# A change to a kernel

A Trainium2 kernel in Tile for eight cores. Each change is traced through the code before it is run; then its result is given, and at the end why.

## The inputs

From the reference program:

~~~python
kernel_name = 'mk_flamingo_gated_d1_seqx_r8_df9345'
~~~

The reference program's inputs, by name, type and shape, before any split over the cores:

~~~text
x: bfloat16 [8, 256, 128]
ctx_1024: bfloat16 [8, 256, 128]
g_xattn: bfloat16 [1]
g_ffn: bfloat16 [1]
L0_xattn_Wq: bfloat16 [128, 128]
L0_xattn_bq: bfloat16 [128]
L0_xattn_Wk: bfloat16 [128, 128]
L0_xattn_bk: bfloat16 [128]
L0_xattn_Wv: bfloat16 [128, 128]
L0_xattn_bv: bfloat16 [128]
L0_xattn_Er: bfloat16 [256, 8]
L0_ffn_gate_w: bfloat16 [15, 128]
L0_ffn_fc1_w: bfloat16 [15, 256, 128]
L0_ffn_fc1_b: bfloat16 [15, 256]
L0_ffn_geglu_mult: bfloat16 [15, 128]
L0_ffn_fc2_w: bfloat16 [15, 128, 128]
L0_ffn_fc2_b: bfloat16 [15, 128]
L0_ffn_s_fc1_w: bfloat16 [512, 128]
L0_ffn_s_fc1_b: bfloat16 [512]
L0_ffn_s_geglu_mult: bfloat16 [256]
L0_ffn_s_fc2_w: bfloat16 [128, 256]
L0_ffn_s_fc2_b: bfloat16 [128]
~~~

## The kernel

This version passes the check below.

~~~python
import concourse.bass as bass
from concourse import bass_isa, mybir
BF = mybir.dt.bfloat16
F32 = mybir.dt.float32
I32 = mybir.dt.int32
U32 = mybir.dt.uint32
ACT = mybir.ActivationFunctionType
ALU = mybir.AluOpType
AX = mybir.AxisListType
C0 = 4
IPW = 140
BIG = -3.0e38
SCALE = 8.0 ** -0.5
ALL8 = ("core_a", "core_b", "hbm")
def input_shard_spec():
    return {
        "x": (ALL8, None, None),
        "ctx_1024": (ALL8, None, None),
        "L0_ffn_s_fc1_w": (ALL8, None),
        "L0_ffn_s_fc1_b": (ALL8,),
        "L0_ffn_fc2_w": (None, ALL8, None),
        "L0_ffn_s_fc2_w": (ALL8, None),
    }
def kernel(tc, ins, outs):
    nc = tc.nc
    ET = mybir.EngineType
    with (
        tc.sbuf_pool(name="sb", bufs=1) as sb,
        tc.sbuf_pool(name="wk", bufs=3) as wk,
        tc.psum_pool(name="ps", bufs=2) as ps,
        tc.manual_schedule(engines={ET.PE, ET.Activation, ET.DVE, ET.Pool, ET.SP}),
    ):
        _body(nc, tc, ins, outs[0], sb, wk, ps)
def _body(nc, tc, ins, out, sb, wk, ps):
    def T(shape, name, dt=BF):
        return sb.tile(shape, dt, name=name)
    def mtile(shape, dt, name):
        return ps.tile(shape, dt, name=name, tag="m")
    x_sb = T([128, 2, 128], "x_sb")
    ctx_sb = T([128, 2, 128], "ctx_sb")
    ipad = T([128, IPW], "ipad")
    wqkv = T([128, 3, 128], "wqkv")
    wq2 = T([128, 128], "wq2")
    bk = T([128, 1], "bk")
    er = T([128, 2, 8], "er")
    m4 = T([128, 4], "m4")
    m16 = T([128, 16], "m16")
    mask1t = T([128, 16, 32], "mask1")
    ErS = T([128, 3, 384], "ErS")
    gx = T([128, 2], "gx")
    bv_bc = T([128, 128], "bv_bc")
    w1n = T([128, 4, 128], "w1n")
    wsn = T([64, 128], "wsn")
    w2n = T([120, 2, 128], "w2n")
    w2sn = T([16, 2, 128], "w2sn")
    slA = T([128, 64], "slA")
    slB = T([128, 784], "slB")
    GA = T([128, 8, 64], "GA")
    GB = T([128, 8, 784], "GB")
    mu = T([17, 128], "mu")
    gwn = T([16, 128], "gwn")
    fb = T([128, 5, 128], "fb")
    wz = T([128, 256], "wz")
    eps = T([128, 1], "eps", F32)
    xh = T([128, 2, 128], "xh")
    erz = T([128, 2, 544], "erz")
    xT = T([128, 264], "xT")
    V1 = T([128, 2, 16, 9], "V1")
    xh2 = T([128, 2, 128], "xh2")
    comb = T([128, 2, 5, 128], "comb")
    W1 = [T([128, 16, 32], f"W1_{i}") for i in range(8)]
    W2 = [T([128, 16, 11, 4], f"W2_{i}") for i in range(2)]
    PTa = T([128, 16, 256], "PTa")
    PTb = T([128, 16, 256], "PTb")
    qT = T([128, 256], "qT")
    kT = T([128, 256], "kT")
    cT = T([128, 256], "cT")
    wT = T([128, 3, 128], "wT")
    wqR = T([128, 16, 4, 8], "wqR")
    x1 = T([128, 2, 128], "x1", F32)
    xb = T([128, 2, 128], "xb", F32)
    def zero(eng, ap):
        eng.memset(ap.bitcast(U32), 0)
    zero(nc.gpsimd, ipad[:])
    nc.gpsimd.affine_select(out=ipad[:], in_=ipad[:], pattern=[[-1, IPW]], compare_op=ALU.not_equal, fill=1.0,
                            base=C0, channel_multiplier=1)
    zero(nc.gpsimd, fb[:].rearrange("p a b -> p (a b)"))
    nc.scalar.preload_act_table_set("natural_log_exp_and_others")
    nc.sync.dma_start(x_sb[:], ins["x"][0].rearrange("(p b) d -> p b d", b=2))
    nc.scalar.dma_start(er[:], ins["L0_xattn_Er"][:, :].rearrange("(b p) d -> p b d", p=128))
    nc.sync.dma_start(wqkv[:, 0, :], ins["L0_xattn_Wq"][:, :])
    with nc.allow_non_contiguous_dma(reason="bias columns"):
        nc.scalar.dma_start(wq2[:, 127:128], ins["L0_xattn_bq"][:].rearrange("(p o) -> p o", o=1))
    nc.sync.dma_start(ctx_sb[:], ins["ctx_1024"][0].rearrange("(p b) d -> p b d", b=2))
    nc.scalar.dma_start(wqkv[:, 1, :], ins["L0_xattn_Wk"][:, :])
    nc.sync.dma_start(wqkv[:, 2, :], ins["L0_xattn_Wv"][:, :])
    with nc.allow_non_contiguous_dma(reason="bias columns"):
        nc.sync.dma_start(bk[:], ins["L0_xattn_bk"][:].rearrange("(p o) -> p o", o=1))
    nc.sync.dma_start(wsn[:], ins["L0_ffn_s_fc1_w"][:, :])
    nc.sync.dma_start(w2n[:], ins["L0_ffn_fc2_w"][:, :, :].rearrange("e d f -> (e d) f").rearrange("(k p) f -> p k f", p=120))
    blk = (nc.sync.partition_id() * 15) // 4
    nc.sync.dma_start(w1n[:], ins["L0_ffn_fc1_w"][:, :, :].rearrange("e f d -> (e f) d")[bass.ds(blk * 128, 512), :]
                      .rearrange("(j p) d -> p j d", p=128))
    nc.sync.dma_start(slB[127:128, 0:512],
                      ins["L0_ffn_fc1_b"][:, :].rearrange("(o e) f -> o (e f)", o=1)[:, bass.ds(blk * 128, 512)])
    nc.sync.dma_start(w2sn[:], ins["L0_ffn_s_fc2_w"][:, :].rearrange("d (u f) -> d u f", u=2))
    nc.sync.dma_start(slA[127:128, :], ins["L0_ffn_s_fc1_b"][:].rearrange("(o f) -> o f", o=1))
    nc.sync.dma_start(mu[0:2, :], ins["L0_ffn_s_geglu_mult"][:].rearrange("(t p) -> t p", p=128))
    nc.sync.dma_start(mu[2:17, :], ins["L0_ffn_geglu_mult"][:, :])
    nc.sync.dma_start(gwn[0:15, :], ins["L0_ffn_gate_w"][:, :])
    nc.sync.dma_start(gx[:, 0:1], ins["g_xattn"][:].partition_broadcast(128))
    nc.sync.dma_start(gx[:, 1:2], ins["g_ffn"][:].partition_broadcast(128))
    for q in range(3):
        nc.sync.dma_start(fb[32 * q:32 * q + 1, :, :], ins["L0_ffn_fc2_b"][5 * q:5 * q + 5, :].rearrange("(o e) d -> o e d", o=1))
    nc.sync.dma_start(fb[96:97, 0, :], ins["L0_ffn_s_fc2_b"][:].rearrange("(o d) -> o d", o=1))
    nc.sync.dma_start(bv_bc[:], ins["L0_xattn_bv"][:].partition_broadcast(128))
    ident = ipad[:, C0:C0 + 128]
    mask1 = mask1t[:]
    zero(nc.vector, wz[:])
    zero(nc.vector, erz[:].rearrange("p a b -> p (a b)"))
    nc.vector.memset(eps[:], 1e-5)
    nc.vector.memset(xh[:, :, 127:128], 1.0)
    zero(nc.vector, xT[:, 256:264])
    with nc.allow_low_precision("sums of zeros and one 1"):
        nc.vector.tensor_reduce(m4[:], ident.rearrange("p (s i d) -> p i s d", s=4, i=4), AX.XY, ALU.add)
        nc.vector.tensor_reduce(m16[:], ident.rearrange("p (h d) -> p h d", d=8), AX.X, ALU.add)
    nc.vector.tensor_copy(mask1, m16[:].unsqueeze(2).to_broadcast([128, 16, 32]))
    zero(nc.gpsimd, ErS[:].rearrange("p a b -> p (a b)"))
    nc.gpsimd.affine_select(out=ErS[96:128, :, 256:384], in_=ErS[96:128, :, 256:384], pattern=[[0, 3], [-1, 128]],
                            compare_op=ALU.is_ge, fill=BIG, base=-1, channel_multiplier=1)
    for f in range(2):
        nc.gpsimd.tensor_copy(W2[f][96:128], ident[96:128, 96:100].unsqueeze(1).unsqueeze(1).to_broadcast([32, 16, 11, 4]))
    nc.gpsimd.memset(V1[:, :, :, 8:9], 1.0)
    zero(nc.gpsimd, PTb[:, :, 0:128])
    bk32 = T([128, 1], "bk32", F32)
    nc.gpsimd.tensor_copy(bk32[:], bk[:])
    nc.gpsimd.memset(xh2[:, :, 126:128], 1.0)
    zero(nc.gpsimd, comb[:].rearrange("p a b c -> p (a b c)"))
    nc.gpsimd.memset(comb[:, :, 0, 96:97], 1.0)
    def stile(shape, name, dt=F32):
        return ps.tile(shape, dt, name=name, tag="S", bufs=4)
    S0 = stile([128, 512], "S0")
    wp0 = stile([128, 256], "wp0")
    def spin(n):
        for _ in range(n):
            nc.tensor.matmul(wp0[:], wz[:, 0:128], wz[:], start=True, stop=True)
    spin(12)
    def stats(src):
        mv = wk.tile([128, 2, 2], F32, name="mv")
        st = wk.tile([128, 2, 6], F32, name="st")
        for b in range(2):
            nc.vector.bn_stats(st[:, b, :], src[:, b, :])
        for b in range(2):
            nc.vector.bn_aggr(mv[:, b, :], st[:, b, :])
        rs = wk.tile([128, 2], F32, name="rs")
        nc.scalar.activation(rs[:], mv[:, :, 1], ACT.Ln, bias=eps[:])
        nc.scalar.activation(rs[:], rs[:], ACT.Exp, scale=-0.5)
        return mv, rs
    def normed(src, dst, mv, rs, eng1=nc.vector):
        for b in range(2):
            (eng1 if b else nc.vector).tensor_scalar(
                dst[:, b, 0:127], src[:, b, 0:127], mv[:, b, 0:1], rs[:, b:b + 1], ALU.subtract, ALU.mult)
    mv1, rs1 = stats(x_sb)
    for b in range(2):
        nc.vector.tensor_copy(
            erz[:, b, :].rearrange("p (i c) -> p i c", c=136)[:, :, 0:128].rearrange(
                "p i (s e) -> p i s e", e=32)[:, :, 0:3, 0:8],
            er[:, b, :].unsqueeze(1).unsqueeze(1).to_broadcast([128, 4, 3, 8]))
    def e_mm(b):
        for i in range(4):
            nc.tensor.matmul(S0[:, 128 * b:128 * b + 132], erz[:, b, 128 * i:128 * i + 128],
                             ipad[:, C0 - i:C0 - i + 132], start=(b == 0 and i == 0), stop=(b == 1 and i == 3),
                             skip_group_check=True)
    e_mm(0)
    nc.vector.tensor_scalar(wq2[:, 0:127], wqkv[:, 0, 0:127], wqkv[:, 0, 127:128], None, ALU.subtract)
    tq = mtile([128, 128], BF, "tq")
    nc.tensor.transpose(tq[:], wq2[:], ident)
    e_mm(1)
    normed(x_sb, xh, mv1, rs1)
    nc.scalar.copy(wT[:, 0, :], tq[:])
    nc.scalar.copy(wqR[:], tq[:].rearrange("p (h d) -> p h d", d=8).unsqueeze(2).to_broadcast([128, 16, 4, 8]))
    t1 = mtile([128, 2, 128], BF, "t1")
    for b in range(2):
        nc.tensor.transpose(t1[:, b, :], xh[:, b, :], ident)
    nc.vector.tensor_copy(xT[:, 0:256].rearrange("d (p b) -> d b p", b=2), t1[:])
    tc_ = stile([128, 2, 128], "tc_", BF)
    for i in range(2):
        nc.tensor.transpose(tc_[:, i, :], ctx_sb[:, i, :], ident)
    tk = stile([128, 128], "tk", BF)
    nc.tensor.transpose(tk[:], wqkv[:, 1, :], ident)
    nc.vector.tensor_copy(cT[:].rearrange("d (p b) -> d b p", b=2), tc_[:])
    nc.scalar.copy(wT[:, 1, :], tk[:])
    spin(1)
    for s in range(3):
        nc.scalar.copy(ErS[32 * s:32 * s + 32, s, 0:260], S0[32 * s:32 * s + 32, 0:260])
    q_ps = mtile([128, 256], F32, "q_ps")
    nc.tensor.matmul(q_ps[:], wT[:, 0, :], xT[:, 0:256], start=True, stop=True)
    nc.vector.tensor_copy(qT[:], q_ps[:])
    def rp_mm(f, hb):
        xv = xT[:, 132 * f:132 * f + 132].rearrange("p (k s i) -> p k s i", s=3, i=4)
        rp = ps.tile([128, 8, 11, 4], F32, name="rp", tag="r")
        for h in range(8):
            for s in range(3):
                nc.tensor.matmul(rp[32 * s:32 * s + 32, h, :, :],
                                 wqR[:, 8 * hb + h, :, :].rearrange("p a b -> p (a b)"),
                                 xv[:, :, s, :], start=True, stop=True)
        return rp
    def build_w2(f, hb, rp):
        nc.vector.tensor_tensor(
            W2[f][0:96, 8 * hb:8 * hb + 8, :, :], rp[0:96],
            m4[0:96].unsqueeze(1).unsqueeze(1).to_broadcast([96, 8, 11, 4]), ALU.mult)
    def build_w1(ic, eng=nc.vector):
        eng.tensor_tensor(
            W1[ic][:], qT[:, 32 * ic:32 * ic + 32].unsqueeze(1).to_broadcast([128, 16, 32]), mask1, ALU.mult)
    build_w1(0)
    rp = rp_mm(0, 0)
    build_w2(0, 0, rp)
    k_ps = mtile([128, 256], F32, "k_ps")
    nc.tensor.matmul(k_ps[:], wT[:, 1, :], cT[:], start=True, stop=True)
    nc.scalar.activation(kT[:], k_ps[:], ACT.Identity, bias=bk32[:])
    build_w1(1)
    rp = rp_mm(0, 1)
    build_w2(0, 1, rp)
    tv = mtile([128, 128], BF, "tv")
    nc.tensor.transpose(tv[:], wqkv[:, 2, :], ident)
    nc.scalar.copy(wT[:, 2, :], tv[:])
    def qk(ic, jb):
        S = stile([128, 16, 32], "S")
        nc.tensor.matmul(S[:], kT[:, 128 * jb:128 * jb + 128], W1[ic][:], start=True, stop=False,
                         skip_group_check=True)
        return S
    def rel(S, ic, jb):
        for gi in range(8):
            g = 8 * ic + gi
            s, slot = g % 3, g // 3
            c0 = 255 - 4 * g + 128 * jb
            nc.tensor.matmul(S[:, :, 4 * gi:4 * gi + 4], ErS[:, s, c0:c0 + 128],
                             W2[slot // 11][:, :, slot % 11, :], start=False,
                             stop=(gi == 7), skip_group_check=True)
    def rel_exp(S, ic, jb):
        rel(S, ic, jb)
        pt = PTa if jb == 0 else PTb
        nc.scalar.activation(pt[:, :, 32 * ic:32 * ic + 32], S[:], ACT.Exp, scale=SCALE)
    def scores(ic, jb):
        rel_exp(qk(ic, jb), ic, jb)
    S00 = qk(0, 0)
    v_ps = mtile([128, 2, 128], F32, "v_ps")
    for b in range(2):
        nc.tensor.matmul(v_ps[:, b, :], cT[:, 128 * b:128 * b + 128], wT[:, 2, :], start=True, stop=True)
    nc.scalar.copy(V1[:, :, :, 0:8], v_ps[:].rearrange("p b (h d) -> p b h d", d=8))
    rp10 = rp_mm(1, 0)
    S10 = qk(1, 0)
    rel_exp(S00, 0, 0)
    rel_exp(S10, 1, 0)
    build_w1(2)
    build_w1(3)
    rp11 = rp_mm(1, 1)
    scores(2, 0)
    scores(3, 0)
    build_w2(1, 0, rp10)
    build_w2(1, 1, rp11)
    build_w1(4)
    build_w1(5, nc.gpsimd)
    build_w1(6, nc.gpsimd)
    build_w1(7, nc.gpsimd)
    gws = T([16, 128], "gws")
    nc.gpsimd.tensor_tensor(gws[0:15, :], gwn[0:15, :], gwn[0:15, 127:128].to_broadcast([15, 128]), ALU.subtract)
    w1s = T([128, 4, 128], "w1s")
    wss = T([64, 128], "wss")
    nc.vector.tensor_tensor(w1s[:], w1n[:], w1n[:, :, 127:128].to_broadcast([128, 4, 128]), ALU.subtract)
    nc.vector.tensor_tensor(wss[:], wsn[:], wsn[:, 127:128].to_broadcast([64, 128]), ALU.subtract)
    scores(4, 0)
    scores(5, 0)
    muT = T([128, 17], "muT")
    gT = T([128, 16], "gT")
    tm = mtile([128, 64], BF, "tm")
    tw = mtile([128, 864], BF, "tw")
    nc.tensor.transpose(tm[:, 0:17], mu[:], ident[0:17, 0:17])
    nc.tensor.transpose(tm[:, 32:47], gws[0:15, :], ident[0:15, 0:15])
    for j in range(4):
        nc.tensor.transpose(tw[:, 128 * j:128 * j + 128], w1s[:, j, :], ident)
    nc.tensor.transpose(tw[:, 784:848], wss[:], ident[0:64, 0:64])
    for u in range(2):
        nc.tensor.transpose(tw[:, 512 + 16 * u:528 + 16 * u], w2sn[:, u, :], ident[0:16, 0:16])
        nc.tensor.transpose(tw[:, 544 + 120 * u:664 + 120 * u], w2n[:, u, :], ident[0:120, 0:120])
    nc.vector.tensor_copy(muT[:], tm[:, 0:17])
    nc.vector.tensor_copy(gT[:, 0:15], tm[:, 32:47])
    nc.vector.tensor_copy(slA[0:127, :], tw[0:127, 784:848])
    nc.vector.tensor_copy(slB[0:127, 0:512], tw[0:127, 0:512])
    nc.vector.tensor_tensor(slB[:, 512:784].rearrange("p (u d) -> p u d", d=16),
                            tw[:, 512:784].rearrange("p (u d) -> p u d", d=16),
                            muT[:].unsqueeze(2).to_broadcast([128, 17, 16]), ALU.mult)
    with tc.collective(replica_groups=[list(range(8))], shared_outs=[GA[:], GB[:]], sems=1) as cc:
        (recv,) = cc.sems
        inc = cc.remote_dma_broadcast_einops(GA[:], slA[:], remote_sem=recv, repeat="R p f -> S p R f")
        inc += cc.remote_dma_broadcast_einops(GB[:], slB[:], remote_sem=recv, repeat="R p f -> S p R f")
        cc.wait_inc(recv, inc, acquire=[GA[:], GB[:]])
    scores(6, 0)
    scores(7, 0)
    tg = T([128, 2], "tg", F32)
    ta = T([128, 2], "ta", F32)
    tb = T([128, 2], "tb", F32)
    tsg = T([128, 2], "tsg", F32)
    nc.scalar.activation(ta[:], gx[:], ACT.Abs)
    nc.scalar.activation(tsg[:], gx[:], ACT.Sign)
    nc.scalar.activation(ta[:], ta[:], ACT.Exp, scale=-2.0)
    nc.vector.tensor_scalar(tb[:], ta[:], 1.0, None, ALU.add)
    nc.vector.reciprocal(tb[:], tb[:])
    nc.vector.tensor_scalar(ta[:], ta[:], -1.0, 1.0, ALU.mult, ALU.add)
    nc.vector.tensor_tensor(ta[:], ta[:], tb[:], ALU.mult)
    nc.vector.tensor_tensor(tg[:], ta[:], tsg[:], ALU.mult)
    nc.vector.scalar_tensor_tensor(
        xb[:], bv_bc[:].unsqueeze(1).to_broadcast([128, 2, 128]), tg[:, 0:1], x_sb[:], ALU.mult, ALU.add)
    scores(4, 1)
    scores(5, 1)
    scores(6, 1)
    scores(7, 1)
    def w1T(u, t):
        if u < 2:
            return GA[:].rearrange("p r f -> p (r f)")[:, 256 * t + 128 * u:256 * t + 128 * u + 128]
        k = 2 * (u - 2) + t
        r = max(r for r in range(8) if r * 15 // 4 <= k)
        j = k - r * 15 // 4
        return GB[:, r, 128 * j:128 * j + 128]
    def w2T(u):
        return GB[:, :, 512 + 16 * u:528 + 16 * u]
    def spin2(n):
        wp = ps.tile([128, 512], F32, name="wp", tag="r")
        for _ in range(n):
            nc.tensor.matmul(wp[:, 0:256], wz[:, 0:128], wz[:], start=True, stop=True)
    lib_t = T([128, 2], "lib_t")
    nc.gpsimd.partition_broadcast(lib_t[:], xh2[0:1, 0, 126:128])
    def weighted_values():
        O = mtile([128, 2, 16, 9], F32, "O")
        for b in range(2):
            for h in range(16):
                nc.tensor.matmul(O[:, b, h, :], PTa[:, h, :].rearrange("j (p b) -> j b p", b=2)[:, b, :],
                                 V1[:, 0, h, :], start=(b == 0 and h == 0), stop=False, skip_group_check=True)
        for b in range(2):
            for h in range(16):
                nc.tensor.matmul(O[:, b, h, :], PTb[:, h, :].rearrange("j (p b) -> j b p", b=2)[:, b, :],
                                 V1[:, 1, h, :], start=False, stop=True, skip_group_check=True)
        rec = wk.tile([128, 2, 16], F32, name="rec", bufs=1)
        nc.vector.reciprocal(rec[:], O[:, :, :, 8])
        at = wk.tile([128, 2, 16, 8], F32, name="at")
        nc.vector.scalar_tensor_tensor(
            at[:], O[:, :, :, 0:8], tg[:, 0:1],
            rec[:].unsqueeze(3).to_broadcast([128, 2, 16, 8]), ALU.mult, ALU.mult)
        nc.vector.tensor_tensor(x1[:], at[:].rearrange("p b h d -> p b (h d)"), xb[:], ALU.add)
        return rec
    x2T = T([128, 256], "x2T")
    combT = T([128, 5, 256], "combT")
    mine = T([128, 2, 128], "mine")
    Bsb = T([128, 15, 256], "Bsb")
    ok = T([128, 2, 16], "ok")
    nok = T([1, 1], "nok", I32)
    ones = T([128, 1], "ones")
    nc.vector.memset(ones[:], 1.0)
    def count_ok(rec):
        nc.vector.tensor_scalar(ok[:], rec[:], 2.0 ** -80, None, ALU.is_ge)
        nc.vector.scalar_tensor_tensor(ok[:], rec[:], 2.0 ** 80, ok[:], ALU.is_le, ALU.mult)
    def moe(rec=None):
        if rec is not None:
            spin2(20)
        mv, rs = stats(x1)
        normed(x1, xh2, mv, rs)
        t3 = mtile([128, 256], BF, "t3")
        for b in range(2):
            nc.tensor.transpose(t3[:, 128 * b:128 * b + 128], xh2[:, b, :], ident)
        nc.vector.tensor_copy(x2T[:], t3[:])
        groups = [(0, 1)] + [(2 + 2 * i, 3 + 2 * i) for i in range(7)] + [(16,)]
        X, G, GE, XC, A = {}, {}, {}, {}, {}
        def pe_xg(k):
            G[k] = stile([128, 2, 256], "G")
            X[k] = stile([128, 2, 256], "X")
            for t, dst in ((1, G[k]), (0, X[k])):
                for i, u in enumerate(groups[k]):
                    nc.tensor.matmul(dst[:, i, :], w1T(u, t), x2T[:], start=True, stop=True)
        def act_gelu(k):
            n = len(groups[k])
            GE[k] = wk.tile([128, 2, 256], BF, name="ge")
            nc.scalar.activation(GE[k][:, 0:n, :], G[k][:, 0:n, :], ACT.Gelu)
        def dve_t(k):
            n = len(groups[k])
            XC[k] = wk.tile([128, 2, 256], BF, name="xc", bufs=9)
            nc.vector.tensor_tensor(XC[k][:, 0:n, :], X[k][:, 0:n, :], GE[k][:, 0:n, :], ALU.mult)
            if k == 0:
                A[k] = XC[k]
        def mul_a(k, eng=nc.vector):
            n = len(groups[k])
            e = groups[k][0] - 2
            A[k] = wk.tile([128, 2, 256], BF, name="a", bufs=8)
            eng.tensor_tensor(A[k][:, 0:n, :], XC[k][:, 0:n, :], Bsb[:, e:e + n, :], ALU.mult)
        def pe_y(k):
            for i, u in enumerate(groups[k]):
                for b in range(2):
                    nc.tensor.matmul(y[:, b, :], A[k][:, i, 128 * b:128 * b + 128], w2T(u),
                                     start=(k == 0 and i == 0 and b == 0), stop=(k == 8), skip_group_check=True)
        spin2(2)
        lg = mtile([128, 2, 16], F32, "lg")
        for b in range(2):
            nc.tensor.matmul(lg[:, b, 0:15], x2T[:, 128 * b:128 * b + 128], gT[:, 0:15], start=True, stop=True)
        mx = wk.tile([128, 2, 8], F32, name="mx")
        nmx = wk.tile([128, 2], F32, name="nmx")
        ex = wk.tile([128, 2, 15], F32, name="ex")
        em = wk.tile([128, 2, 15], F32, name="em")
        sa = wk.tile([128, 2], F32, name="sa")
        st3 = wk.tile([128, 2], F32, name="st3")
        for b in range(2):
            nc.vector.max(mx[:, b, :], lg[:, b, 0:15])
        nc.vector.tensor_scalar(nmx[:], mx[:, :, 0], -1.0, None, ALU.mult)
        for b in range(2):
            nc.scalar.activation(ex[:, b, :], lg[:, b, 0:15], ACT.Exp, bias=nmx[:, b:b + 1],
                                 accum_out=sa[:, b:b + 1])
        nc.scalar.preload_act_table_set("gelu_and_others")
        if rec is not None:
            count_ok(rec)
        pe_xg(0)
        pe_xg(1)
        for b in range(2):
            nc.vector.scalar_tensor_tensor(em[:, b, :], lg[:, b, 0:15], mx[:, b, 2:3], ex[:, b, :],
                                           ALU.is_ge, ALU.mult, accum_out=st3[:, b:b + 1])
        nc.vector.scalar_tensor_tensor(st3[:], sa[:], 1e-20, st3[:], ALU.mult, ALU.add)
        nc.vector.reciprocal(st3[:], st3[:])
        nc.vector.tensor_tensor(
            comb[:, :, :, 0:96].rearrange("p b j (q c) -> p b q j c", c=32)[:, :, :, :, 0],
            em[:].rearrange("p b (q j) -> p b q j", j=5),
            st3[:].unsqueeze(2).unsqueeze(3).to_broadcast([128, 2, 3, 5]), ALU.mult)
        y = mtile([128, 2, 128], F32, "y")
        if rec is not None:
            nps = mtile([1, 32], F32, "nps")
            nc.tensor.matmul(nps[:], ones[:], ok[:].rearrange("p b h -> p (b h)"), start=True, stop=True)
            spin2(12)
        for j0, j1 in ((0, 3), (3, 5)):
            tcm = ps.tile([128, 3, 256], BF, name="tcm", tag="r")
            for j in range(j0, j1):
                for b in range(2):
                    nc.tensor.transpose(tcm[:, j - j0, 128 * b:128 * b + 128], comb[:, b, j, :], ident)
            nc.vector.tensor_copy(combT[:, j0:j1, :], tcm[:, 0:j1 - j0, :])
        for q in range(3):
            nc.gpsimd.partition_broadcast(Bsb[:, 5 * q:5 * q + 5, :], combT[32 * q:32 * q + 1, :, :])
        for k in range(9):
            act_gelu(k)
            dve_t(k)
            if k < 7:
                pe_xg(k + 2)
            if k == 2:
                pe_y(0)
            if k == 5:
                mul_a(1)
                if rec is not None:
                    with nc.allow_low_precision("a count"):
                        nc.vector.tensor_reduce(nok[:], nps[:], AX.X, ALU.add)
            if k == 6:
                mul_a(2)
                mul_a(3)
            if k == 7:
                mul_a(4)
                pe_y(1)
        for j in range(5):
            for b in range(2):
                nc.tensor.matmul(y[:, b, :], combT[:, j, 128 * b:128 * b + 128], fb[:, j, :], start=False,
                                 stop=False, skip_group_check=True)
        for k in (5, 6, 7, 8):
            mul_a(k)
        for k in (2, 3, 4, 5, 6, 7, 8):
            pe_y(k)
        good = nc.values_load(nok[0:1, 0:1], min_val=0, max_val=4096) if rec is not None else None
        nc.vector.scalar_tensor_tensor(mine[:], y[:], tg[:, 1:2], x1[:], ALU.mult, ALU.add)
        return good
    rec = weighted_values()
    good = moe(rec)
    with tc.If(good < 4096):
        nc.scalar.preload_act_table_set("natural_log_exp_and_others")
        Ssb = [T([128, 512], f"Ssb{i}", F32) for i in range(2)]
        Msb = [T([128, 512], f"Msb{i}", F32) for i in range(2)]
        for ic in range(8):
            n = 1 if ic < 4 else 2
            for jb in range(n):
                S = qk(ic, jb)
                rel(S, ic, jb)
                nc.vector.tensor_copy(Ssb[jb][:], S[:].rearrange("p h i -> p (h i)"))
                nc.gpsimd.partition_all_reduce(Msb[jb][:], Ssb[jb][:], 128, bass_isa.ReduceOp.max)
            if n == 2:
                nc.vector.tensor_tensor(Msb[0][:], Msb[0][:], Msb[1][:], ALU.max)
            for jb in range(n):
                nc.vector.tensor_tensor(Ssb[jb][:], Ssb[jb][:], Msb[0][:], ALU.subtract)
                nc.scalar.activation((PTa, PTb)[jb][:, :, 32 * ic:32 * ic + 32],
                                     Ssb[jb][:].rearrange("p (h i) -> p h i", i=32), ACT.Exp, scale=SCALE)
        weighted_values()
        moe()
    every = T([128, 8, 256], "every")
    with tc.collective(replica_groups=[list(range(8))], shared_outs=[every[:]], sems=2) as cc:
        incs = [cc.remote_dma_broadcast_einops(
            every[64 * i:64 * i + 64], mine[64 * i:64 * i + 64].rearrange("p b d -> p (b d)"), remote_sem=cc.sems[i],
            repeat="R p f -> S p R f") for i in range(2)]
        for i in range(2):
            cc.wait_inc(cc.sems[i], incs[i], acquire=[every[64 * i:64 * i + 64]])
            (nc.scalar if i else nc.sync).dma_start(
                out[:, :, :].rearrange("r (p b) d -> p r (b d)", b=2)[64 * i:64 * i + 64], every[64 * i:64 * i + 64])
~~~

## The check

Each version is built for the chip and then run in the instruction-level simulator with its race detector on. The run must end, and the outputs must be finite and agree with the reference within bounds. A version can fail by a data race, a semaphore race, a deadlock, NaN or inf, wrong values, a read of memory that it has not written, or a refusal by the build. The simulator fills memory that was never written with NaN and refuses most reads of bytes that still belong to an earlier tile. Tile gives a tile its slot at its first write; tiles of one tag take their slots in the order in which the code first writes them, while other ready work may be reordered; a deadlock over slots is found when the kernel is built.

## Change 1, to the kernel above

~~~diff
--- before.py
+++ after.py
@@ -9,7 +9,7 @@
 AX = mybir.AxisListType
 C0 = 4
 IPW = 140
-BIG = -3.0e38
+BIG = -1.0e30
 SCALE = 8.0 ** -0.5
 ALL8 = ("core_a", "core_b", "hbm")
 def input_shard_spec():
~~~

### Trace

1. The diff has one hunk with one line: the constant `BIG` goes from -3.0e38 to -1.0e30. No tile, shape, PSUM bank, tag, semaphore or index is altered. The name is read once, as `fill=BIG` in the `affine_select` over `ErS[96:128, :, 256:384]`.

2. What the fill lands on. `ErS` is bf16 `[128, 3, 384]`, zeroed by `zero(nc.gpsimd, ErS[...])`. The select takes `base=-1, channel_multiplier=1, pattern=[[0, 3], [-1, 128]]` with `is_ge`. The tested value is p - 1 - c, for local partition p and column 256 + c. It keeps the zero where c < p and fills where c >= p. Rows 96 to 99 therefore hold BIG from columns 256, 257, 258 and 259 onward, in all three s planes. The later `nc.scalar.copy(ErS[32 * s:32 * s + 32, s, 0:260], ...)` writes partitions 0 to 95 only, so the mask rows survive it.

3. Is -1.0e30 representable in bf16? The format has an 8-bit exponent like fp32, so it rounds to a nearby finite value. The old -3.0e38 sat close to the top of the range; the new one is far from overflow. The operand types of the Pool instruction do not change.

4. How the value reaches scores. `rel` multiplies `ErS[:, s, c0:c0 + 128]` by `W2[slot // 11][:, :, slot % 11, :]`. Rows 96 to 127 of `W2` are copied from `ident[96:128, 96:100]`, so row 96 + i has a 1 at column i and zeros elsewhere; rows 100 to 127 are zero. For query 4g + i and key j, the added term is ErS[96 + i, s, c0 + j], with `c0 = 255 - 4 * g + 128 * jb`. It is BIG when 255 - 4g + 128jb + j >= 256 + i, that is, when key 128jb + j exceeds query 4g + i.
   - First trip, g = 0, jb = 0: columns 255 to 382, inside 384. For i = 0, j = 0 reads column 255, which is zero, and j = 1 reads 256, which is BIG.
   - Middle, g = 32, jb = 1: c0 = 255, the same pattern on the second key block.
   - Last, g = 63, jb = 1: c0 = 131, columns 131 to 258. For i = 3 the first BIG would be 259, so nothing is masked.

5. Could zero times BIG make NaN? The factor is finite, so each such product is a zero, and rows 100 to 127 add nothing. Each masked element takes exactly one BIG, since each (query, key) pair is written by one `gi` and one row. The fp32 sum is about -1.0e30, with the real score absorbed by rounding.

6. Does -1.0e30 still mask after exp? `nc.scalar.activation(pt..., S[:], ACT.Exp, scale=SCALE)` multiplies by 8 ** -0.5, about 0.354, giving about -3.5e29. The Trainium skill's activation-table page says an exponent at or above the high threshold takes the high saturation cubic, and the ScalarE page describes exp as about 0 far negative. exp underflows fp32 below about -104, so this input and the old one near -1.06e38 both lie enormously past that point. The masked weight is 0 either way, and the column sum from `V1[:, :, :, 8:9]` counts only real keys.

7. Does any row become fully masked? Key 0 is unmasked for every query, since key <= query holds. `PTb[:, :, 0:128]` is zeroed separately and not tied to BIG. So `rec` is unchanged, and `count_ok` compares the same numbers with 2.0 ** -80 and 2.0 ** 80.

8. The fallback under `tc.If(good < 4096)`: does its max or subtraction break? Scores are copied to fp32 `Ssb`, and `partition_all_reduce` takes the max over keys; key 0 in block jb = 0 supplies a real score. For ic = 4, block jb = 1, a wholly masked key block would only give a max of about -1.0e30, which the `ALU.max` with `Msb[0]` discards. `Ssb - Msb[0]` stays near -1.0e30, finite, and exp gives 0 again. The smaller magnitude leaves more room than before.

9. Timing and ordering: the select remains the same Pool instruction between the same neighbours, with the same bytes. No wait, collective or slot order depends on the value, so races and deadlocks get no new path.

10. Weighing up: no fault was found. The riskiest point is whether the weaker mask still drives exp to zero; `ACT.Exp, scale=SCALE` on about -1.0e30 closes it, as real scores would have to be of order 1e30 to compete. The forecast is that this version passes.

Verdict before the run: it passes the check (chance of passing: 97 in 100).

### Result

The version passed the check.

## Why change 1 passed

A near version produced NaN or inf:

~~~text
concourse.bass_interp.WorkerFailure: Worker process crashed during simulation: 1 (exit code 1), 2 (exit code 1), 3 (exit code 1), 4 (exit code 1), 5 (exit code 1), 6 (exit code 1), 7 (exit code 1), 8 (exit code 1)
Worker 1 raised bass_rust.NonfiniteError: dt.float32@S_327_set:[[512, 128], [1, 512]]_scaled_and_biased has 57088 nonfinite elements, 87.109375%
(The other workers' errors are in this exception's `raised`, and on stderr.)
~~~

From that version to this one:

~~~diff
--- before.py
+++ after.py
@@ -10,5 +10,5 @@
 C0 = 4
 IPW = 140
-BIG = -3.0e38
+BIG = -1.0e30
 SCALE = 8.0 ** -0.5
 ALL8 = ("core_a", "core_b", "hbm")
@@ -241,5 +241,5 @@
         rel(S, ic, jb)
         pt = PTa if jb == 0 else PTb
-        nc.scalar.activation(pt[:, :, 32 * ic:32 * ic + 32], S[:], ACT.Exp, scale=60 * SCALE)
+        nc.scalar.activation(pt[:, :, 32 * ic:32 * ic + 32], S[:], ACT.Exp, scale=SCALE)
     def scores(ic, jb):
         rel_exp(qk(ic, jb), ic, jb)
~~~

The value enters as the bf16 `fill=BIG`, and is used again as fp32 when `nc.scalar.activation(pt[..], S[:], ACT.Exp, scale=SCALE)` multiplies it before exp. The deciding rule is arithmetic, and the message names the operand as `scaled_and_biased`: the product must stay inside fp32, about 3.4e38. ScalarE forms `func(scale * in + bias)`, as the Trainium skill's ScalarE page says.

Here the product is about -1.0e30 × 0.354 = -3.5e29, finite and far below exp's underflow, so masked weights are 0. Key 0 stays unmasked for every query.

The near version had `scale=60 * SCALE`, about 21.2. With BIG at -3.0e38 the product is about -6.4e39, beyond fp32. The count fits the first block: queries 0 to 31 against keys 0 to 127 mask 127 - q keys each, 3568 in all, and 16 heads give 57088, exactly the message's number of nonfinite elements.

Both differing lines bear on it. The earlier kernel, BIG -3.0e38 with plain `SCALE`, gives -1.06e38 and passed. BIG -1.0e30 with 60 × SCALE would give about -2.1e31, finite, though its values were not run.

On a chip. No chip run of this version is shown, and a pass in the simulator leaves that open.

The trace in hindsight. Step 6 decided it: the scaled mask is finite and exp gives 0. Step 8 is false in "for ic = 4, block jb = 1, a wholly masked key block": query 128 with key 128 has c0 = 255 - 128 + 128 = 255, j = 0, i = 0, column 255, which is zero, so that block always keeps an unmasked key for each query. The conclusion there does not depend on it. Step 10 put the risk in too weak a mask; the near version shows overflow of the scaled mask to be the other side, which step 6's numbers already covered. The pass settles that the -1.0e30 mask is strong enough on these inputs. Whether the fallback arm ran is not shown.

To carry over. When a finite mask constant or the scale applied to it changes, multiply the two: the product must stay inside fp32 and still lie far below the point where exp underflows.
